# Moving the per-row sum of the top weight matrix from the Vector engine to accumulating Scalar-engine copies

A Trainium2 kernel in raw Bass, reviewed for correctness before it was run.

## The reference

~~~python
import numpy as np
import jax
import jax.numpy as jnp
def _softmax(x, axis=-1):
    return jax.nn.softmax(x, axis=axis)
def _gelu(x):
    return jax.nn.gelu(x, approximate=True)
def _silu(x):
    return jax.nn.silu(x)
def _sigmoid(x):
    return jax.nn.sigmoid(x)
def _layernorm(x, axis=-1, eps=1e-05):
    m = jnp.mean(x, axis=axis, keepdims=True)
    v = jnp.var(x, axis=axis, keepdims=True)
    return (x - m) / jnp.sqrt(v + eps)
def _scatter_add(tgt, idx, src, axis=0):
    return tgt.at[idx].add(src)
def _segment_sum(src, seg, n):
    return jax.ops.segment_sum(src, seg, n)
kernel_name = 'mk_rec_standalone_d1_rec_r8_e3ab16'
def setup_inputs(seed: int=0):
    np.random.seed(seed)
    _w = jnp.asarray
    def _rec_inputs():
        import jax
        import jax.numpy as jnp
        _rk = jax.random.key(seed)
        r_dense_features = -0.00338568 + 1.0005 * jax.random.normal(jax.random.fold_in(_rk, 1), (2048, 13), jnp.float32)
        r_sparse_features = jnp.stack([jax.random.randint(jax.random.fold_in(jax.random.fold_in(_rk, 2), 0), (2048,), 2, 12500, jnp.int32), jax.random.randint(jax.random.fold_in(jax.random.fold_in(_rk, 2), 1), (2048,), 1, 99999, jnp.int32), jax.random.randint(jax.random.fold_in(jax.random.fold_in(_rk, 2), 2), (2048,), 0, 12500, jnp.int32), jax.random.randint(jax.random.fold_in(jax.random.fold_in(_rk, 2), 3), (2048,), 5, 12500, jnp.int32), jax.random.randint(jax.random.fold_in(jax.random.fold_in(_rk, 2), 4), (2048,), 20, 99993, jnp.int32), jax.random.randint(jax.random.fold_in(jax.random.fold_in(_rk, 2), 5), (2048,), 0, 99993, jnp.int32), jax.random.randint(jax.random.fold_in(jax.random.fold_in(_rk, 2), 6), (2048,), 2, 99999, jnp.int32), jax.random.randint(jax.random.fold_in(jax.random.fold_in(_rk, 2), 7), (2048,), 2, 99995, jnp.int32), jax.random.randint(jax.random.fold_in(jax.random.fold_in(_rk, 2), 8), (2048,), 0, 99999, jnp.int32), jax.random.randint(jax.random.fold_in(jax.random.fold_in(_rk, 2), 9), (2048,), 2, 99986, jnp.int32), jax.random.randint(jax.random.fold_in(jax.random.fold_in(_rk, 2), 10), (2048,), 4, 99999, jnp.int32), jax.random.randint(jax.random.fold_in(jax.random.fold_in(_rk, 2), 11), (2048,), 15, 99999, jnp.int32), jax.random.randint(jax.random.fold_in(jax.random.fold_in(_rk, 2), 12), (2048,), 0, 99989, jnp.int32), jax.random.randint(jax.random.fold_in(jax.random.fold_in(_rk, 2), 13), (2048,), 5, 99990, jnp.int32), jax.random.randint(jax.random.fold_in(jax.random.fold_in(_rk, 2), 14), (2048,), 2, 99996, jnp.int32), jax.random.randint(jax.random.fold_in(jax.random.fold_in(_rk, 2), 15), (2048,), 3, 99994, jnp.int32), jax.random.randint(jax.random.fold_in(jax.random.fold_in(_rk, 2), 16), (2048,), 0, 99998, jnp.int32), jax.random.randint(jax.random.fold_in(jax.random.fold_in(_rk, 2), 17), (2048,), 13, 99998, jnp.int32), jax.random.randint(jax.random.fold_in(jax.random.fold_in(_rk, 2), 18), (2048,), 10, 12498, jnp.int32), jax.random.randint(jax.random.fold_in(jax.random.fold_in(_rk, 2), 19), (2048,), 0, 99999, jnp.int32), jax.random.randint(jax.random.fold_in(jax.random.fold_in(_rk, 2), 20), (2048,), 0, 99995, jnp.int32), jax.random.randint(jax.random.fold_in(jax.random.fold_in(_rk, 2), 21), (2048,), 1, 99998, jnp.int32), jax.random.randint(jax.random.fold_in(jax.random.fold_in(_rk, 2), 22), (2048,), 1, 99997, jnp.int32), jax.random.randint(jax.random.fold_in(jax.random.fold_in(_rk, 2), 23), (2048,), 2, 99989, jnp.int32), jax.random.randint(jax.random.fold_in(jax.random.fold_in(_rk, 2), 24), (2048,), 6, 12500, jnp.int32), jax.random.randint(jax.random.fold_in(jax.random.fold_in(_rk, 2), 25), (2048,), 2, 99995, jnp.int32)], axis=1)
        return (r_dense_features, r_sparse_features)
    r_dense_features, r_sparse_features = _rec_inputs()
    def _L0_rec_setup():
        import jax, jax.numpy as jnp
        import numpy as np
        NUM_TABLES = 26
        VOCAB = 12500
        EMBED_DIM = 64
        N_DENSE = 13
        LN_BOT = 64
        LN_TOP = 256
        BATCH = 2048
        key = jax.random.key(seed)
        ks = jax.random.split(key, 7)
        dense_features = jax.random.normal(ks[0], (BATCH, N_DENSE), dtype=jnp.float32)
        sparse_features = jax.random.randint(ks[1], (BATCH, NUM_TABLES), 0, VOCAB, dtype=jnp.int32)
        tables = jax.random.normal(ks[2], (NUM_TABLES, VOCAB, EMBED_DIM), dtype=jnp.float32) * 0.01
        W_bot = jax.random.normal(ks[3], (N_DENSE, LN_BOT), dtype=jnp.float32) * 0.1
        b_bot = jnp.zeros((LN_BOT,), dtype=jnp.float32)
        top_in = NUM_TABLES * EMBED_DIM + LN_BOT
        W_top = jax.random.normal(ks[4], (top_in, LN_TOP), dtype=jnp.float32) * 0.02
        b_top = jnp.zeros((LN_TOP,), dtype=jnp.float32)
        return {'dense_features': dense_features, 'sparse_features': sparse_features, 'tables': tables, 'W_bot': W_bot, 'b_bot': b_bot, 'W_top': W_top, 'b_top': b_top}
    _L0_rec_all = _L0_rec_setup()
    _L0_rec_in = {k: v for k, v in _L0_rec_all.items() if k in ('tables', 'W_bot', 'b_bot', 'W_top', 'b_top')}
    del _L0_rec_all
    return {'r_dense_features': r_dense_features, 'r_sparse_features': r_sparse_features, 'L0_rec_tables': _L0_rec_in['tables'], 'L0_rec_W_bot': _L0_rec_in['W_bot'], 'L0_rec_b_bot': _L0_rec_in['b_bot'], 'L0_rec_W_top': _L0_rec_in['W_top'], 'L0_rec_b_top': _L0_rec_in['b_top']}
def reference(r_dense_features, r_sparse_features, L0_rec_tables, L0_rec_W_bot, L0_rec_b_bot, L0_rec_W_top, L0_rec_b_top):
    import jax
    import jax.numpy as jnp
    def _L0_rec_ref(dense_features, sparse_features, tables, W_bot, b_bot, W_top, b_top):
        import jax, jax.numpy as jnp
        import numpy as np
        NUM_TABLES = 26
        VOCAB = 12500
        EMBED_DIM = 64
        N_DENSE = 13
        LN_BOT = 64
        LN_TOP = 256
        BATCH = 2048
        B = dense_features.shape[0]
        emb = jax.vmap(lambda tab, idx: tab[idx], in_axes=(0, 1))(tables, sparse_features)
        sparse_vec = jnp.transpose(emb, (1, 0, 2)).reshape(B, NUM_TABLES * EMBED_DIM)
        dense_vec = dense_features @ W_bot + b_bot
        z = jnp.concatenate([sparse_vec, dense_vec], axis=1)
        top = z @ W_top + b_top
        out = jax.nn.sigmoid(jnp.mean(top, axis=1))
        return out
    y = _L0_rec_ref(r_dense_features, r_sparse_features, L0_rec_tables, L0_rec_W_bot, L0_rec_b_bot, L0_rec_W_top, L0_rec_b_top)
    return y
_drawn_inputs = setup_inputs
def setup_inputs(seed=0):
    import zlib
    import numpy as np
    out = dict(_drawn_inputs(seed))
    spreads = {'L0_rec_b_bot': (0.0, 2.0), 'L0_rec_b_top': (0.0, 2.0)}
    factors = {'r_dense_features': 8.0, 'L0_rec_tables': 58.214, 'L0_rec_W_bot': 8.0, 'L0_rec_W_top': 8.0}
    for name, (base, spread) in spreads.items():
        noise = np.random.default_rng([zlib.crc32(name.encode()), seed]).standard_normal(out[name].shape)
        drawn = base * np.exp(spread * noise) if base else spread * noise
        out[name] = jnp.asarray(drawn.astype(out[name].dtype))
    for name, factor in factors.items():
        out[name] = (out[name] * factor).astype(out[name].dtype)
    return out
~~~

## The kernel before

This version passed the check below.

~~~python
from contextlib import ExitStack
import concourse.bass as bass
from concourse import mybir
P = 128
F32 = mybir.dt.float32
I32 = mybir.dt.int32
U32 = mybir.dt.uint32
ALU = mybir.AluOpType
ACT = mybir.ActivationFunctionType
AX = mybir.AxisListType
SLOTS = 8
RING = 4
SPANS = (8, 4, 2, 1)
ROW_BITS = 14
J_BITS = 5
NOTHING = float(1 << 20)
NO_KEY = float(1 << 22)
def recommender_head(nc, dense, sparse, tables, w_bot_t, b_bot, w_top, b_top, out):
    T, VOCAB, D = tables.shape
    B, NF = dense.shape
    NTOP = w_top.shape[1]
    J = B // P
    L = J * T
    OWN = RING * SLOTS
    MAX_ROUNDS = L // SLOTS
    LAST = VOCAB - 1
    TPAD = 32
    QUADS = P // TPAD
    HALVES = SLOTS // QUADS
    FIRST = 2
    TP = T // 2
    DC = NF + 1
    MIN_FULL = 2 * RING
    LAST_ROUND = RING
    IDLE = float(((T - 1) << ROW_BITS) + LAST)
    assert B % P == 0 and D == 64 and T % 2 == 0 and T <= TPAD and L % SLOTS == 0
    assert FIRST * J >= SLOTS
    assert VOCAB < 1 << ROW_BITS and J < (1 << J_BITS) - 1
    assert T << (ROW_BITS + J_BITS) <= 1 << 24 and NOTHING > 2 * IDLE
    assert MAX_ROUNDS - 1 - RING < (sum(SPANS) + 1) * RING and 3 * NOTHING < NO_KEY
    table_rows = tables.rearrange("t v d -> (t v) d")
    with ExitStack() as ctx:
        def sb(name, shape, dt=F32):
            return ctx.enter_context(nc.sbuf_tensor(name, shape, dt))
        def psum(name, shape):
            return ctx.enter_context(nc.psum_tensor(name, shape, F32))
        def sem(name):
            return ctx.enter_context(nc.semaphore(name))
        idx = sb("idx", [P, J, T], I32)
        dense_sb = sb("dense_sb", [P, J, NF])
        wt_sb = sb("wt_sb", [P, TP, NTOP])
        wd_sb = sb("wd_sb", [D, NTOP])
        last_rows = sb("last_rows", [T, D])
        wbot_sb = sb("wbot_sb", [D, DC])
        btop_sb = sb("btop_sb", [D, NTOP // D])
        iota_t = sb("iota_t", [P, TPAD])
        iota_j = sb("iota_j", [P, 2, J])
        iota_col = sb("iota_col", [P, P])
        iota_row = sb("iota_row", [P, 1])
        iota_slot = sb("iota_slot", [P, SLOTS])
        j_part = sb("j_part", [P, J])
        ident = sb("ident", [P, P])
        ones = sb("ones", [P, P])
        key_base = sb("key_base", [P, J, T])
        wrap = sb("wrap", [P, J, T])
        row = sb("row", [P, J, T])
        key_all = sb("key_all", [P, J, T])
        keys_row = sb("keys_row", [P, 2 * L + SLOTS])
        keys = keys_row[:, 0:2 * L].rearrange("p (o j t) -> p o j t", o=2, j=J)
        at_last = sb("at_last", [P, J, T])
        partner_last = sb("partner_last", [P, J, T])
        n_last = sb("n_last", [P, 2])
        missed = sb("missed", [P, 1])
        n_last_all = sb("n_last_all", [P, 1])
        n_minus = sb("n_minus", [P, 1])
        n_own = sb("n_own", [P, 1])
        mix = sb("mix", [P, 1])
        diag = sb("diag", [P, 3, P])
        greater = sb("greater", [P, P])
        rank = sb("rank", [P, 1])
        pair = sb("pair", [P, P])
        pair_mix = sb("pair_mix", [P, P])
        mix_partner = sb("mix_partner", [P, 1])
        mix_int = sb("mix_int", [P, 1], U32)
        n_partner = sb("n_partner", [P, 1], U32)
        n_partner_f = sb("n_partner_f", [P, 1])
        own_1 = sb("own_1", [P, 1])
        own_slots = sb("own_slots", [P, 1])
        pair_sum = sb("pair_sum", [P, 1], I32)
        pair_mean_f = sb("pair_mean_f", [P, 1])
        pair_mean = sb("pair_mean", [P, 1], I32)
        n_slots_f = sb("n_slots_f", [P, 1])
        n_slots = sb("n_slots", [P, 1], I32)
        from_partner = sb("from_partner", [P, 1])
        quota = sb("quota", [P, 1])
        left = sb("left", [P, SLOTS])
        n_less_1 = sb("n_less_1", [P, 1], I32)
        last_index = sb("last_index", [P, 1], I32)
        last_slots = sb("last_slots", [P, 1])
        in_use = sb("in_use", [P, SLOTS])
        no_keys = sb("no_keys", [P, SLOTS])
        kept = sb("kept", [P, SLOTS])
        taken = sb("taken", [P, SLOTS])
        last_dots = sb("last_dots", [P, SLOTS])
        for_partner = sb("for_partner", [P, 1])
        pair_less_own = sb("pair_less_own", [P, P])
        goes_to = sb("goes_to", [P, P])
        end_j = sb("end_j", [P, J])
        end_sum = sb("end_sum", [P, J])
        top = sb("top", [P, RING + 1, SLOTS])
        size = sb("size", [P, RING + 1, SLOTS])
        code = sb("code", [P, RING + 1, SLOTS], I32)
        tab_row = sb("tab_row", [P, RING + 1, SLOTS], I32)
        tab = sb("tab", [P, RING + 1, SLOTS], I32)
        j_code = sb("j_code", [P, RING + 1, SLOTS], I32)
        side = sb("side", [P, RING + 1, SLOTS])
        j_side = sb("j_side", [P, RING + 1, SLOTS])
        j_of = sb("j_of", [P, RING + 1, SLOTS])
        flat = sb("flat", [P, RING + 1, SLOTS], U32)
        got = sb("got", [P, RING + 1, SLOTS, D])
        is_tab = sb("is_tab", [P, RING + 1, SLOTS, TPAD])
        is_j = sb("is_j", [P, RING + 1, 2 * J, SLOTS])
        is_tab_t = sb("is_tab_t", [P, 3, HALVES, P])
        products = sb("products", [P, SLOTS, D])
        dots = sb("dots", [P, SLOTS])
        by_j = sb("by_j", [P, 2 * J, SLOTS])
        round_sum = sb("round_sum", [P, 2 * J])
        acc = sb("acc", [P, 2 * J])
        wsum = sb("wsum", [P, TP])
        wdsum = sb("wdsum", [D, 1])
        w_cols = sb("w_cols", [D, QUADS, TPAD])
        w_diag = sb("w_diag", [P, QUADS, D])
        w_dense = sb("w_dense", [D, 1])
        bsum = sb("bsum", [D, 1])
        prods = sb("prods", [D, T + DC])
        coef = sb("coef", [P, T + DC])
        last_part = sb("last_part", [P, J, T])
        dense_part = sb("dense_part", [P, J, NF])
        last_sum = sb("last_sum", [P, J])
        dense_sum = sb("dense_sum", [P, J])
        warm = sb("warm", [1, 1])
        prob = sb("prob", [P, J])
        ps_turn = psum("ps_turn", [P, 2, 512])
        ps_wsel = psum("ps_wsel", [P, 2, SLOTS, D])
        ps_pair = psum("ps_pair", [P, 4, P])
        ps_partner = psum("ps_partner", [P, SLOTS, D])
        ps_w = psum("ps_w", [P, 3, P])
        ps_coef = psum("ps_coef", [P, 2, 256])
        idx_in = sem("idx_in")
        weights_in = sem("weights_in")
        small_in = sem("small_in")
        iotas_ready = sem("iotas_ready")
        vec = sem("vec")
        vec_pick = sem("vec_pick")
        vec_sum = sem("vec_sum")
        consts_ready = sem("consts_ready")
        diag_ready = sem("diag_ready")
        spread = sem("spread")
        pair_ready = sem("pair_ready")
        partner_rows = sem("partner_rows")
        slots_ready = sem("slots_ready")
        wsum_ready = sem("wsum_ready")
        w_moved = sem("w_moved")
        w_cols_ready = sem("w_cols_ready")
        w_in_rows = sem("w_in_rows")
        w_ready = sem("w_ready")
        rows_turned = sem("rows_turned")
        prods_ready = sem("prods_ready")
        coef_ready = sem("coef_ready")
        flat_ready = sem("flat_ready")
        gathered = [sem(f"gathered{b}") for b in range(RING)]
        masks_ready = sem("masks_ready")
        turned = sem("turned")
        copied = sem("copied")
        selected = sem("selected")
        used = sem("used")
        logit_ready = sem("logit_ready")
        prob_ready = sem("prob_ready")
        stored = sem("stored")
        vec_last = sem("vec_last")
        last_flat_ready = sem("last_flat_ready")
        last_masks_ready = sem("last_masks_ready")
        last_turned = sem("last_turned")
        last_copied = sem("last_copied")
        last_selected = sem("last_selected")
        last_gathered = [sem(f"last_gathered{s}") for s in range(SLOTS)]
        vec_tail = sem("vec_tail")
        end_ready = sem("end_ready")
        their_rows = ps_partner[:, :, :].rearrange("p s d -> p (s d)")[:, 0:L]
        block = ctx.enter_context(nc.Block())
        NSUM = 4
        NPICK_OWN = 8
        NPICK = 12
        def ring_turns(eng, full, one_round):
            rounds_left = eng.alloc_register("rounds_left")
            eng.reg_alu(rounds_left, full - RING, MIN_FULL - RING, op=ALU.max)
            more = eng.snap(rounds_left, min_val=MIN_FULL - RING, max_val=MAX_ROUNDS - 1 - RING)
            for span in SPANS:
                made = eng.snap(more // (RING * 2 * span) * (2 * span), min_val=0, max_val=sum(SPANS))
                with eng.If(made * RING + span * RING <= more):
                    with eng.Fori(0, span) as one:
                        turn = eng.snap(made + one + 1, min_val=1, max_val=sum(SPANS))
                        for h in range(RING):
                            one_round(turn, h, True)
            whole = eng.snap(more // RING, min_val=0, max_val=sum(SPANS))
            def rest(h):
                with eng.If(whole * RING + h < more):
                    one_round(eng.snap(whole + 1, min_val=1, max_val=sum(SPANS) + 1), h, False)
                    if h + 2 < RING:
                        rest(h + 1)
            rest(0)
        def load_slots(eng):
            eng.wait_ge(slots_ready, 1)
            n = eng.value_load(n_slots[0:1, 0:1], min_val=MIN_FULL * SLOTS + 1, max_val=L)
            full_rounds = eng.alloc_register("full_rounds")
            eng.reg_alu(full_rounds, (n - 1) // SLOTS, MIN_FULL, op=ALU.max)
            full = eng.snap(full_rounds, min_val=MIN_FULL, max_val=MAX_ROUNDS - 1)
            return full, eng.snap(n - full * SLOTS, min_val=1, max_val=SLOTS)
        def later_last_slots(eng, in_last, one_slot, s=1):
            with eng.If(in_last > s):
                one_slot(s)
                if s + 1 < SLOTS:
                    later_last_slots(eng, in_last, one_slot, s + 1)
        @block.sync
        def _(sp):
            sp.dma_start(idx[:, :, :], sparse.rearrange("(p j) t -> p j t", p=P)).then_inc(idx_in, 16)
            sp.dma_start(wt_sb[:, :, :], w_top[0:T * D, :].rearrange("(c q) n -> q c n", q=P)).then_inc(weights_in, 16)
            sp.dma_start(wd_sb[:, :], w_top[T * D:T * D + D, :]).then_inc(weights_in, 16)
            sp.wait_ge(prob_ready, 1)
            sp.dma_start(out.rearrange("(p j) -> p j", p=P), prob[:, :]).then_inc(stored, 16)
            sp.wait_ge(stored, 16)
        @block.gpsimd
        def _(pool):
            def iota(tile, pattern, base=0, per_partition=0):
                pool.iota(tile, pattern, base=base, channel_multiplier=per_partition,
                          allow_small_or_imprecise_dtypes=True).then_inc(iotas_ready, 1)
            iota(iota_t[:, :], [[1, TPAD]])
            iota(iota_j[:, 0, :], [[1, J]], base=1)
            iota(iota_j[:, 1, :], [[-1, J]], base=-1)
            iota(iota_col[:, :], [[1, P]])
            iota(iota_row[:, :], [[0, 1]], per_partition=1)
            iota(iota_slot[:, :], [[-1, SLOTS]], base=-OWN)
            due = pool.alloc_register("due")
            pool.reg_mov(due, 1)
            def gather(b, s):
                pool.indirect_dma_start(
                    got[:, b, s, :], None, table_rows,
                    bass.IndirectOffsetOnAxis(ap=flat[:, b, s:s + 1], axis=0),
                ).then_inc(gathered[b], 16)
            for b in range(RING):
                pool.wait_ge(flat_ready, b + 1)
                for s in range(SLOTS):
                    gather(b, s)
            full, in_last = load_slots(pool)
            pool.reg_mov(due, RING + 1)
            def gather_round(turn, b, followed):
                pool.wait_ge(flat_ready, due)
                pool.reg_add(due, due, 1)
                for s in range(SLOTS):
                    gather(b, s)
            ring_turns(pool, full, gather_round)
            def gather_last(s):
                pool.indirect_dma_start(
                    got[:, LAST_ROUND, s, :], None, table_rows,
                    bass.IndirectOffsetOnAxis(ap=flat[:, LAST_ROUND, s:s + 1], axis=0),
                ).then_inc(last_gathered[s], 16)
            were_due = pool.alloc_register("were_due")
            were_full = pool.alloc_register("were_full")
            pool.reg_alu(were_due, due, 1, op=ALU.subtract)
            pool.reg_alu(were_full, were_due, MIN_FULL, op=ALU.max)
            pool.wait_ge(flat_ready, were_full)
            pool.wait_ge(last_flat_ready, 1)
            later_last_slots(pool, in_last, gather_last)
            gather_last(0)
        @block.scalar
        def _(act):
            act.dma_start(dense_sb[:, :, :], dense.rearrange("(p j) f -> p j f", p=P)).then_inc(small_in, 16)
            act.dma_start(last_rows[:, :], tables[:, LAST, :]).then_inc(small_in, 16)
            act.dma_start(wbot_sb[:, 0:NF], w_bot_t).then_inc(small_in, 16)
            act.dma_start(wbot_sb[:, NF:DC], b_bot.rearrange("(d o) -> d o", o=1)).then_inc(small_in, 16)
            act.dma_start(btop_sb[:, :], b_top.rearrange("(d n) -> d n", d=D)).then_inc(small_in, 16)
            act.wait_ge(consts_ready, 1)
            act.activation(warm[:, :], warm[:, :], ACT.Sigmoid)
            def copy_turned(r, q):
                act.wait_ge(turned, r + 1)
                act.activation(is_tab_t[:, q, :, :], ps_turn[:, q, 0:HALVES * P].rearrange("p (k c) -> p k c", k=HALVES),
                               ACT.Copy).then_inc(copied, 1)
            for r in range(RING):
                if r >= 2:
                    act.wait_ge(selected, r - 1)
                copy_turned(r, r % 2)
            full, _ = load_slots(act)
            def copy_round(turn, h, followed):
                act.wait_ge(selected, turn * RING + (h - 1))
                copy_turned(turn * RING + h, h % 2)
            ring_turns(act, full, copy_round)
            act.wait_ge(last_turned, 1)
            act.activation(is_tab_t[:, 2, :, :], ps_coef[:, 1, :].rearrange("p (k c) -> p k c", k=HALVES),
                           ACT.Copy).then_inc(last_copied, 1)
            act.wait_ge(logit_ready, 1)
            act.activation(prob[:, :], ps_pair[:, 3, 0:J], ACT.Sigmoid).then_inc(prob_ready, 1)
        @block.tensor
        def _(pe):
            def spread_diag(k):
                pe.wait_ge(diag_ready, k + 1)
                pe.matmul(ps_pair[:, k, :], ones[:, :], diag[:, k, :], start=True, stop=True).then_inc(spread, 1)
            pe.wait_ge(consts_ready, 1)
            spread_diag(0)
            spread_diag(1)
            pe.wait_ge(pair_ready, 1)
            pe.matmul(their_rows, pair[:, :], row[:, :, :], start=True, stop=True).then_inc(partner_rows, 1)
            spread_diag(2)
            pe.wait_ge(small_in, 16 * 5)
            pe.transpose(ps_w[0:D, 2, 0:T], last_rows[:, :], ident[0:T, 0:T]).then_inc(rows_turned, 1)
            pe.wait_ge(wsum_ready, 1)
            pe.matmul(ps_w[0:D, 0, 0:TP], ident[:, 0:D], wsum[:, :], start=True, stop=True)
            pe.matmul(ps_w[0:D, 0, TP:2 * TP], ident[:, D:2 * D], wsum[:, :], start=True, stop=True).then_inc(w_moved, 1)
            pe.wait_ge(w_cols_ready, 2)
            pe.matmul(ps_w[:, 1, 0:D], w_cols[:, :, :], ident[0:D, 0:D], start=True, stop=True).then_inc(w_in_rows, 1)
            pe.wait_ge(prods_ready, 1)
            pe.matmul(ps_coef[:, 0, 0:T + DC], ones[0:D, :], prods[:, :], start=True, stop=True).then_inc(coef_ready, 1)
            def turn_mask(r, b, q):
                pe.wait_ge(masks_ready, r + 1)
                for k in range(HALVES):
                    mm = pe.transpose(ps_turn[:, q, k * P:(k + 1) * P], is_tab[:, b, k * QUADS:(k + 1) * QUADS, :],
                                      ident[:, :])
                mm.then_inc(turned, 1)
            def select(r, q):
                pe.wait_ge(copied, r + 1)
                for k in range(HALVES):
                    mm = pe.matmul(ps_wsel[:, q, k * QUADS:(k + 1) * QUADS, :], is_tab_t[:, q, k, :], w_diag[:, :, :],
                                   start=True, stop=True)
                mm.then_inc(selected, 1)
            pe.wait_ge(w_ready, QUADS)
            for r in range(RING):
                turn_mask(r, r, r % 2)
                if r >= 2:
                    pe.wait_ge(used, r - 1)
                select(r, r % 2)
            full, in_last = load_slots(pe)
            def select_round(turn, h, followed):
                turn_mask(turn * RING + h, h, h % 2)
                pe.wait_ge(used, turn * RING + (h - 1))
                select(turn * RING + h, h % 2)
            ring_turns(pe, full, select_round)
            pe.wait_ge(last_masks_ready, 1)
            for k in range(HALVES):
                mm = pe.transpose(ps_coef[:, 1, k * P:(k + 1) * P], is_tab[:, LAST_ROUND, k * QUADS:(k + 1) * QUADS, :],
                                  ident[:, :])
            mm.then_inc(last_turned, 1)
            pe.wait_ge(last_copied, 1)
            for k in range(HALVES):
                mm = pe.matmul(ps_partner[:, k * QUADS:(k + 1) * QUADS, :], is_tab_t[:, 2, k, :], w_diag[:, :, :],
                               start=True, stop=True)
            mm.then_inc(last_selected, 1)
            tail_steps = pe.alloc_register("tail_steps")
            pe.wait_ge(vec_sum, full * NSUM)
            pe.reg_alu(tail_steps, in_last * 2 - 1, 1, op=ALU.max)
            pe.wait_ge(vec_tail, tail_steps)
            pe.matmul(ps_pair[:, 3, 0:J], ident[:, :], acc[:, 0:J], start=True, stop=False)
            pe.matmul(ps_pair[:, 3, 0:J], pair[:, :], acc[:, J:2 * J], start=False, stop=False)
            pe.wait_ge(end_ready, 2)
            pe.matmul(ps_pair[:, 3, 0:J], goes_to[:, :], end_sum[:, :], start=False, stop=True).then_inc(logit_ready, 1)
        @block.vector
        def _(v):
            v.memset(ones[:, :], 1.0).then_inc(vec, 1)
            v.memset(w_diag[:, :, :], 0.0).then_inc(vec, 1)
            v.memset(w_cols[:, :, :], 0.0).then_inc(vec, 1)
            v.memset(acc[:, :], 0.0).then_inc(vec, 1)
            v.memset(warm[:, :], 1.0).then_inc(vec, 1)
            v.wait_ge(iotas_ready, 3)
            v.tensor_scalar(j_part[:, :], iota_j[:, 0, :], 1.0 / (1 << J_BITS), None, ALU.mult).then_inc(vec, 1)
            v.wait_ge(vec, 6)
            v.scalar_tensor_tensor(out=key_base[:, :, :], in0=iota_t[:, None, 0:T].broadcast_to([P, J, T]),
                                   scalar=float(1 << ROW_BITS), in1=j_part[:, :, None].broadcast_to([P, J, T]),
                                   op0=ALU.mult, op1=ALU.add).then_inc(vec, 1)
            v.wait_ge(iotas_ready, 5)
            v.tensor_scalar(ident[:, :], iota_col[:, :], iota_row[:, :], None, ALU.is_equal).then_inc(consts_ready, 1)
            def read_keys(before, t0, t1, nth):
                t = slice(t0, t1)
                v.tensor_scalar(wrap[:, :, t], idx[:, :, t], 0.0, float(VOCAB), ALU.is_lt, ALU.mult).then_inc(vec, 1)
                v.wait_ge(vec, before + 1)
                v.scalar_tensor_tensor(out=row[:, :, t], in0=idx[:, :, t], scalar=float(LAST), in1=wrap[:, :, t],
                                       op0=ALU.min, op1=ALU.add).then_inc(vec, 1)
                v.wait_ge(vec, before + 2)
                v.tensor_scalar(at_last[:, :, t], row[:, :, t], float(LAST), 0.0, ALU.is_ge, ALU.add,
                                accum_out=n_last[:, nth:nth + 1]).then_inc(vec, 1)
                v.scalar_tensor_tensor(out=key_all[:, :, t], in0=row[:, :, t], scalar=0.0, in1=key_base[:, :, t],
                                       op0=ALU.max, op1=ALU.add).then_inc(vec, 1)
                v.wait_ge(vec, before + 4)
                v.scalar_tensor_tensor(out=keys[:, 0, :, t], in0=at_last[:, :, t], scalar=-NOTHING, in1=key_all[:, :, t],
                                       op0=ALU.mult, op1=ALU.add).then_inc(vec, 1)
            def pick(before, b, candidates, partners):
                is_last = b == LAST_ROUND
                vec_pick, flat_ready, masks_ready = pick_sems[is_last]
                v.max(top[:, b, :], candidates).then_inc(vec_pick, 1)
                v.wait_ge(vec_pick, before + 1)
                if partners:
                    v.scalar_tensor_tensor(out=size[:, b, :], in0=top[:, b, :], scalar=-1.0, in1=top[:, b, :],
                                           op0=ALU.mult, op1=ALU.max).then_inc(vec_pick, 1)
                    before += 1
                    v.wait_ge(vec_pick, before + 1)
                    v.tensor_scalar(code[:, b, :], size[:, b, :], IDLE, float(1 << J_BITS), ALU.min,
                                    ALU.mult).then_inc(vec_pick, 1)
                else:
                    v.tensor_scalar(code[:, b, :], top[:, b, :], 0.0, float(1 << J_BITS), ALU.max,
                                    ALU.mult).then_inc(vec_pick, 1)
                v.wait_ge(vec_pick, before + 2)
                v.tensor_scalar(tab[:, b, :], code[:, b, :], ROW_BITS + J_BITS, None,
                                ALU.logical_shift_right).then_inc(vec_pick, 1)
                v.tensor_scalar(tab_row[:, b, :], code[:, b, :], J_BITS, None,
                                ALU.logical_shift_right).then_inc(vec_pick, 1)
                v.wait_ge(vec_pick, before + 4)
                v.scalar_tensor_tensor(out=flat[:, b, :], in0=tab[:, b, :], scalar=float(VOCAB - (1 << ROW_BITS)),
                                       in1=tab_row[:, b, :], op0=ALU.mult, op1=ALU.add).then_inc(flat_ready, 1)
                v.tensor_tensor(is_tab[:, b, :, :], tab[:, b, :, None].broadcast_to([P, SLOTS, TPAD]),
                                iota_t[:, None, :].broadcast_to([P, SLOTS, TPAD]), ALU.is_equal).then_inc(masks_ready, 1)
                if is_last:
                    v.tensor_tensor(kept[:, :], top[:, b, :], in_use[:, :], ALU.mult).then_inc(vec, 1)
                    v.wait_ge(vec, 58)
                    v.tensor_tensor(taken[:, :], kept[:, :], no_keys[:, :], ALU.add).then_inc(vec, 1)
                    v.wait_ge(vec, 59)
                    v.match_replace(keys_row[:, :], taken[:, :], keys_row[:, :], -NOTHING).then_inc(vec_pick, 1)
                else:
                    v.match_replace(candidates, top[:, b, :], candidates, -NOTHING).then_inc(vec_pick, 1)
                v.tensor_scalar(j_code[:, b, :], code[:, b, :], (1 << J_BITS) - 1, None,
                                ALU.bitwise_and).then_inc(vec_pick, 1)
                if partners:
                    v.tensor_scalar(side[:, b, :], top[:, b, :], 0.0, -2.0, ALU.is_lt, ALU.mult).then_inc(vec_pick, 1)
                    v.wait_ge(vec_pick, before + 7)
                    v.scalar_tensor_tensor(out=j_side[:, b, :], in0=side[:, b, :], scalar=1.0, in1=j_code[:, b, :],
                                           op0=ALU.add, op1=ALU.mult).then_inc(vec_pick, 1)
                    v.wait_ge(vec_pick, before + 8)
                    v.scalar_tensor_tensor(out=j_of[:, b, :], in0=left[:, :], scalar=0.0, in1=j_side[:, b, :],
                                           op0=ALU.is_gt, op1=ALU.mult).then_inc(vec_pick, 1)
                    v.tensor_scalar(left[:, :], left[:, :], last_slots[:, :] if is_last else float(SLOTS), None,
                                    ALU.subtract).then_inc(vec_pick, 1)
                    v.wait_ge(vec_pick, before + 9)
                else:
                    v.wait_ge(vec_pick, before + 6)
                    v.tensor_copy(j_of[:, b, :], j_code[:, b, :]).then_inc(vec_pick, 1)
                    v.wait_ge(vec_pick, before + 7)
                v.tensor_tensor(is_j[:, b, :, :], j_of[:, b, None, :].broadcast_to([P, 2 * J, SLOTS]),
                                iota_j[:, :, :].rearrange("p o j -> p (o j)")[:, :, None].broadcast_to([P, 2 * J, SLOTS]),
                                ALU.is_equal).then_inc(vec_pick, 1)
            pick_sems = {False: (vec_pick, flat_ready, masks_ready), True: (vec_last, last_flat_ready, last_masks_ready)}
            def add_up(r, picks, landed, b, q):
                before = r * NSUM
                v.wait_ge(vec_pick, picks)
                v.wait_ge(selected, r + 1)
                v.wait_ge(gathered[b], landed)
                v.tensor_tensor(products[:, :, :], got[:, b, :, :], ps_wsel[:, q, :, :], ALU.mult).then_inc(used, 1)
                v.wait_ge(used, r + 1)
                v.tensor_reduce(dots[:, :], products[:, :, :], AX.X, ALU.add).then_inc(vec_sum, 1)
                v.wait_ge(vec_sum, before + 1)
                v.tensor_tensor(by_j[:, :, :], is_j[:, b, :, :], dots[:, None, :].broadcast_to([P, 2 * J, SLOTS]),
                                ALU.mult).then_inc(vec_sum, 1)
                v.wait_ge(vec_sum, before + 2)
                v.tensor_reduce(round_sum[:, :], by_j[:, :, :], AX.X, ALU.add).then_inc(vec_sum, 1)
                v.wait_ge(vec_sum, before + 3)
                v.tensor_tensor(acc[:, :], acc[:, :], round_sum[:, :], ALU.add).then_inc(vec_sum, 1)
            own_keys = keys[:, 0, :, :].rearrange("p j t -> p (j t)")
            all_keys = keys[:, :, :, :].rearrange("p o j t -> p (o j t)")
            v.wait_ge(vec, 7)
            v.wait_ge(idx_in, 16)
            read_keys(7, T - FIRST, T, 0)
            v.wait_ge(vec, 12)
            pick(0, 0, keys[:, 0, :, T - FIRST:T], False)
            read_keys(12, 0, T - FIRST, 1)
            v.wait_ge(vec, 17)
            v.tensor_scalar(missed[:, :], n_last[:, 0:1], -float(FIRST * J - SLOTS), 0.0, ALU.add, ALU.max).then_inc(vec, 1)
            v.tensor_tensor(n_last_all[:, :], n_last[:, 0:1], n_last[:, 1:2], ALU.add).then_inc(vec, 1)
            v.wait_ge(vec, 19)
            v.tensor_tensor(n_minus[:, :], missed[:, :], n_last_all[:, :], ALU.subtract).then_inc(vec, 1)
            v.wait_ge(vec, 20)
            v.tensor_scalar(n_own[:, :], n_minus[:, :], float(L), None, ALU.add).then_inc(vec, 1)
            v.wait_ge(vec, 21)
            v.tensor_scalar(mix[:, :], n_own[:, :], float(P), iota_row[:, :], ALU.mult, ALU.add).then_inc(vec, 1)
            v.wait_ge(vec, 22)
            v.wait_ge(consts_ready, 1)
            v.tensor_scalar(diag[:, 0, :], ident[:, :], mix[:, :], None, ALU.mult).then_inc(diag_ready, 1)
            pick(NPICK_OWN, 1, own_keys, False)
            v.wait_ge(spread, 1)
            v.tensor_scalar(greater[:, :], ps_pair[:, 0, :], mix[:, :], 0.0, ALU.is_gt, ALU.add,
                            accum_out=rank[:, :]).then_inc(vec, 1)
            v.wait_ge(vec, 23)
            v.tensor_scalar(diag[:, 1, :], ident[:, :], rank[:, :], None, ALU.mult).then_inc(diag_ready, 1)
            pick(2 * NPICK_OWN, 2, own_keys, False)
            v.wait_ge(spread, 2)
            v.tensor_scalar(pair[:, :], ps_pair[:, 1, :], rank[:, :], float(P - 1), ALU.add,
                            ALU.is_equal).then_inc(pair_ready, 1)
            v.wait_ge(pair_ready, 1)
            v.tensor_tensor(pair_mix[:, :], pair[:, :], ps_pair[:, 0, :], ALU.mult).then_inc(vec, 1)
            v.wait_ge(vec, 24)
            v.tensor_reduce(mix_partner[:, :], pair_mix[:, :], AX.X, ALU.add).then_inc(vec, 1)
            v.wait_ge(vec, 25)
            v.tensor_copy(mix_int[:, :], mix_partner[:, :]).then_inc(vec, 1)
            v.wait_ge(vec, 26)
            v.tensor_scalar(n_partner[:, :], mix_int[:, :], P.bit_length() - 1, None,
                            ALU.logical_shift_right).then_inc(vec, 1)
            v.tensor_scalar(own_slots[:, :], n_own[:, :], float(OWN), None, ALU.max).then_inc(vec, 1)
            v.wait_ge(vec, 28)
            v.tensor_scalar(own_1[:, :], own_slots[:, :], 1.0, None, ALU.add).then_inc(vec, 1)
            v.tensor_copy(n_partner_f[:, :], n_partner[:, :]).then_inc(vec, 1)
            v.wait_ge(vec, 30)
            v.scalar_tensor_tensor(out=pair_sum[:, :], in0=n_partner_f[:, :], scalar=float(OWN), in1=own_1[:, :],
                                   op0=ALU.max, op1=ALU.add).then_inc(vec, 1)
            v.wait_ge(vec, 31)
            v.tensor_scalar(pair_mean[:, :], pair_sum[:, :], 1, None, ALU.logical_shift_right).then_inc(vec, 1)
            v.wait_ge(vec, 32)
            v.tensor_scalar(pair_mean_f[:, :], pair_mean[:, :], float(MIN_FULL * SLOTS + 1), None, ALU.max).then_inc(vec, 1)
            v.wait_ge(vec, 33)
            v.tensor_scalar(diag[:, 2, :], ident[:, :], pair_mean_f[:, :], None, ALU.mult).then_inc(diag_ready, 1)
            pick(3 * NPICK_OWN, 3, own_keys, False)
            v.wait_ge(spread, 3)
            v.tensor_reduce(n_slots_f[:, :], ps_pair[:, 2, :], AX.X, ALU.max).then_inc(vec, 1)
            v.wait_ge(vec, 34)
            v.tensor_copy(n_slots[:, :], n_slots_f[:, :]).then_inc(slots_ready, 1)
            v.tensor_scalar(from_partner[:, :], n_partner_f[:, :], n_slots_f[:, :], 0.0,
                            ALU.subtract, ALU.max).then_inc(vec, 1)
            v.wait_ge(vec, 35)
            v.tensor_scalar(quota[:, :], from_partner[:, :], own_slots[:, :], n_slots_f[:, :],
                            ALU.add, ALU.min).then_inc(vec, 1)
            v.wait_ge(vec, 36)
            v.wait_ge(iotas_ready, 6)
            v.tensor_scalar(left[:, :], iota_slot[:, :], quota[:, :], None, ALU.add).then_inc(vec, 1)
            v.wait_ge(weights_in, 32)
            v.tensor_reduce(wsum[:, :], wt_sb[:, :, :], AX.X, ALU.add).then_inc(wsum_ready, 1)
            v.tensor_reduce(wdsum[:, :], wd_sb[:, :], AX.X, ALU.add).then_inc(vec, 1)
            v.wait_ge(small_in, 16 * 5)
            v.tensor_reduce(bsum[:, :], btop_sb[:, :], AX.X, ALU.add).then_inc(vec, 1)
            v.wait_ge(vec, 38)
            v.tensor_scalar(w_dense[:, :], wdsum[:, :], 1.0 / NTOP, None, ALU.mult).then_inc(vec, 1)
            v.wait_ge(w_moved, 1)
            for o in range(2):
                v.tensor_scalar(w_cols[:, :, o:T:2], ps_w[0:D, 0, None, o * TP:(o + 1) * TP].broadcast_to([D, QUADS, TP]),
                                1.0 / NTOP, None, ALU.mult).then_inc(w_cols_ready, 1)
            v.wait_ge(vec, 40)
            v.tensor_scalar(prods[:, T:T + DC], wbot_sb[:, :], w_dense[:, :], None, ALU.mult).then_inc(vec, 1)
            v.wait_ge(w_in_rows, 1)
            for k in range(QUADS):
                own = slice(k * TPAD, (k + 1) * TPAD)
                v.tensor_copy(w_diag[own, k, :], ps_w[own, 1, 0:D]).then_inc(w_ready, 1)
            v.wait_ge(rows_turned, 1)
            v.tensor_tensor(prods[:, 0:T], w_cols[:, 0, 0:T], ps_w[0:D, 2, 0:T], ALU.mult).then_inc(vec, 1)
            v.wait_ge(vec, 42)
            v.scalar_tensor_tensor(out=prods[:, T + NF:T + DC], in0=bsum[:, :], scalar=1.0 / NTOP,
                                   in1=prods[:, T + NF:T + DC], op0=ALU.mult, op1=ALU.add).then_inc(prods_ready, 1)
            v.wait_ge(partner_rows, 1)
            row_of = their_rows.rearrange("p (j t) -> p j t", j=J)
            v.scalar_tensor_tensor(out=key_all[:, :, :], in0=row_of, scalar=0.0, in1=key_base[:, :, :],
                                   op0=ALU.max, op1=ALU.add).then_inc(vec, 1)
            v.tensor_scalar(partner_last[:, :, :], row_of, float(LAST), None, ALU.is_ge).then_inc(vec, 1)
            v.wait_ge(vec, 44)
            v.scalar_tensor_tensor(out=keys[:, 1, :, :], in0=partner_last[:, :, :], scalar=-NOTHING, in1=key_all[:, :, :],
                                   op0=ALU.mult, op1=ALU.subtract).then_inc(vec, 1)
            v.wait_ge(coef_ready, 1)
            v.tensor_copy(coef[:, :], ps_coef[:, 0, 0:T + DC]).then_inc(vec, 1)
            v.wait_ge(vec, 46)
            v.tensor_tensor(last_part[:, :, :], at_last[:, :, :], coef[:, None, 0:T].broadcast_to([P, J, T]),
                            ALU.mult).then_inc(vec, 1)
            v.tensor_tensor(dense_part[:, :, :], dense_sb[:, :, :], coef[:, None, T:T + NF].broadcast_to([P, J, NF]),
                            ALU.mult).then_inc(vec, 1)
            v.wait_ge(vec, 48)
            v.tensor_reduce(last_sum[:, :], last_part[:, :, :], AX.X, ALU.add).then_inc(vec, 1)
            v.tensor_reduce(dense_sum[:, :], dense_part[:, :, :], AX.X, ALU.add).then_inc(vec, 1)
            v.wait_ge(vec, 50)
            v.scalar_tensor_tensor(out=acc[:, 0:J], in0=dense_sum[:, :], scalar=coef[:, T + NF:T + DC], in1=last_sum[:, :],
                                   op0=ALU.add, op1=ALU.add).then_inc(vec, 1)
            v.wait_ge(vec, 51)
            for r in range(RING):
                add_up(r, (r + 1) * NPICK_OWN, SLOTS * 16, r, r % 2)
                pick(RING * NPICK_OWN + r * NPICK, r, all_keys, True)
            v.memset(keys_row[:, 2 * L:2 * L + SLOTS], -NO_KEY).then_inc(vec, 1)
            v.tensor_scalar(n_less_1[:, :], n_slots_f[:, :], -1.0, None, ALU.add).then_inc(vec, 1)
            v.wait_ge(vec, 53)
            v.tensor_scalar(last_index[:, :], n_less_1[:, :], SLOTS - 1, None, ALU.bitwise_and).then_inc(vec, 1)
            v.wait_ge(vec, 54)
            v.tensor_scalar(last_slots[:, :], last_index[:, :], 1.0, None, ALU.add).then_inc(vec, 1)
            v.wait_ge(vec, 55)
            v.tensor_scalar(in_use[:, :], iota_slot[:, :], last_slots[:, :], -float(OWN), ALU.add, ALU.is_gt).then_inc(vec, 1)
            v.wait_ge(vec, 56)
            v.tensor_scalar(no_keys[:, :], in_use[:, :], -1.0, NO_KEY, ALU.add, ALU.mult).then_inc(vec, 1)
            pick(0, LAST_ROUND, all_keys, True)
            v.wait_ge(vec_last, NPICK)
            v.tensor_scalar(for_partner[:, :], side[:, LAST_ROUND, 0:1], -0.5, None, ALU.mult).then_inc(vec, 1)
            v.tensor_tensor(pair_less_own[:, :], pair[:, :], ident[:, :], ALU.subtract).then_inc(vec, 1)
            v.wait_ge(vec, 61)
            v.scalar_tensor_tensor(out=goes_to[:, :], in0=pair_less_own[:, :], scalar=for_partner[:, :], in1=ident[:, :],
                                   op0=ALU.mult, op1=ALU.add).then_inc(vec_tail, 1)
            v.tensor_tensor(end_j[:, :], is_j[:, LAST_ROUND, 0:J, 0], is_j[:, LAST_ROUND, J:2 * J, 0],
                            ALU.add).then_inc(vec, 1)
            full, in_last = load_slots(v)
            def sum_round(turn, h, followed):
                r = turn * RING + h
                picked_before = RING * NPICK_OWN + (r - RING) * NPICK
                add_up(r, picked_before + NPICK, turn * (SLOTS * 16) + SLOTS * 16, h, h % 2)
                if followed:
                    with v.If(r + RING < full):
                        pick(picked_before + RING * NPICK, h, all_keys, True)
            ring_turns(v, full, sum_round)
            def dot_last(s):
                v.wait_ge(last_gathered[s], 16)
                return v.scalar_tensor_tensor(out=products[:, s, :], in0=got[:, LAST_ROUND, s, :], scalar=1.0,
                                              in1=ps_partner[:, s, :], op0=ALU.mult, op1=ALU.mult,
                                              accum_out=last_dots[:, s:s + 1])
            def sum_last(s):
                dot_last(s).then_inc(vec_tail, 1)
                v.wait_ge(vec_tail, 2 * s)
                v.scalar_tensor_tensor(out=acc[:, :], in0=is_j[:, LAST_ROUND, :, s], scalar=last_dots[:, s:s + 1],
                                       in1=acc[:, :], op0=ALU.mult, op1=ALU.add).then_inc(vec_tail, 1)
            v.wait_ge(last_selected, 1)
            v.wait_ge(vec_sum, full * NSUM)
            v.wait_ge(vec, 62)
            later_last_slots(v, in_last, sum_last)
            dot_last(0).then_inc(end_ready, 1)
            v.wait_ge(end_ready, 1)
            v.tensor_scalar(end_sum[:, :], end_j[:, :], last_dots[:, 0:1], None, ALU.mult).then_inc(end_ready, 1)
def kernel(**inputs):
    import numpy as _np
    import concourse.bacc as _bacc
    from concourse import mybir as _mybir
    from concourse.bass_utils import run_bass_kernel_spmd as _run
    nc = _bacc.Bacc("TRN2", target_bir_lowering=False, num_devices=1)
    given = {
        "dense": inputs["r_dense_features"],
        "sparse": inputs["r_sparse_features"],
        "tables": inputs["L0_rec_tables"],
        "w_bot_t": _np.ascontiguousarray(_np.asarray(inputs["L0_rec_W_bot"]).T),
        "b_bot": inputs["L0_rec_b_bot"],
        "w_top": inputs["L0_rec_W_top"],
        "b_top": inputs["L0_rec_b_top"],
    }
    arrays, args = {}, []
    for name, a in given.items():
        a = _np.ascontiguousarray(a)
        arrays[f"in_{name}"] = a
        args.append(nc.dram_tensor(f"in_{name}", a.shape, _mybir.dt.from_np(a.dtype), kind="ExternalInput").ap())
    batch = arrays["in_dense"].shape[0]
    args.append(nc.dram_tensor("out_prob", (batch,), _mybir.dt.float32, kind="ExternalOutput").ap())
    recommender_head(nc, *args)
    r = _run(nc, [arrays], core_ids=[0])
    return r.results[0]["out_prob"]
~~~

## The change

The row sums of `w_top` took one long Vector reduction over `wt_sb`, on the engine that also picks keys and adds up rounds. The change gives that work to the Scalar engine, which is idle early on. It makes one `Copy` activation per 128-row block, with `accum_out` writing one column of `wsum` and the copied data going to a two-row scratch tile. The Tensor engine now waits for all `TP` columns before it moves the sums.

~~~diff
--- before.py
+++ after.py
@@ -126,8 +126,9 @@
         by_j = sb("by_j", [P, 2 * J, SLOTS])
         round_sum = sb("round_sum", [P, 2 * J])
         acc = sb("acc", [P, 2 * J])
         wsum = sb("wsum", [P, TP])
+        w_copy = sb("w_copy", [P, 2, NTOP])
         wdsum = sb("wdsum", [D, 1])
         w_cols = sb("w_cols", [D, QUADS, TPAD])
         w_diag = sb("w_diag", [P, QUADS, D])
         w_dense = sb("w_dense", [D, 1])
@@ -280,8 +281,11 @@
             act.dma_start(wbot_sb[:, NF:DC], b_bot.rearrange("(d o) -> d o", o=1)).then_inc(small_in, 16)
             act.dma_start(btop_sb[:, :], b_top.rearrange("(d n) -> d n", d=D)).then_inc(small_in, 16)
             act.wait_ge(consts_ready, 1)
             act.activation(warm[:, :], warm[:, :], ACT.Sigmoid)
+            act.wait_ge(weights_in, 32)
+            for c in range(TP):
+                act.activation(w_copy[:, c % 2, :], wt_sb[:, c, :], ACT.Copy, accum_out=wsum[:, c:c + 1]).then_inc(wsum_ready, 1)
             def copy_turned(r, q):
                 act.wait_ge(turned, r + 1)
                 act.activation(is_tab_t[:, q, :, :], ps_turn[:, q, 0:HALVES * P].rearrange("p (k c) -> p k c", k=HALVES),
                                ACT.Copy).then_inc(copied, 1)
@@ -311,9 +315,9 @@
             pe.matmul(their_rows, pair[:, :], row[:, :, :], start=True, stop=True).then_inc(partner_rows, 1)
             spread_diag(2)
             pe.wait_ge(small_in, 16 * 5)
             pe.transpose(ps_w[0:D, 2, 0:T], last_rows[:, :], ident[0:T, 0:T]).then_inc(rows_turned, 1)
-            pe.wait_ge(wsum_ready, 1)
+            pe.wait_ge(wsum_ready, TP)
             pe.matmul(ps_w[0:D, 0, 0:TP], ident[:, 0:D], wsum[:, :], start=True, stop=True)
             pe.matmul(ps_w[0:D, 0, TP:2 * TP], ident[:, D:2 * D], wsum[:, :], start=True, stop=True).then_inc(w_moved, 1)
             pe.wait_ge(w_cols_ready, 2)
             pe.matmul(ps_w[:, 1, 0:D], w_cols[:, :, :], ident[0:D, 0:D], start=True, stop=True).then_inc(w_in_rows, 1)
@@ -524,9 +528,8 @@
             v.wait_ge(vec, 36)
             v.wait_ge(iotas_ready, 6)
             v.tensor_scalar(left[:, :], iota_slot[:, :], quota[:, :], None, ALU.add).then_inc(vec, 1)
             v.wait_ge(weights_in, 32)
-            v.tensor_reduce(wsum[:, :], wt_sb[:, :, :], AX.X, ALU.add).then_inc(wsum_ready, 1)
             v.tensor_reduce(wdsum[:, :], wd_sb[:, :], AX.X, ALU.add).then_inc(vec, 1)
             v.wait_ge(small_in, 16 * 5)
             v.tensor_reduce(bsum[:, :], btop_sb[:, :], AX.X, ALU.add).then_inc(vec, 1)
             v.wait_ge(vec, 38)
~~~

## The check

The check is the build for the chip, then a run in the instruction-level simulator with its race detector on. The run must end, and the outputs must be finite and agree with the reference within bounds. The ways it can end:

A. it passes
B. a data race: two accesses to the same memory (SBUF, PSUM or DRAM) that nothing orders, a PSUM bank conflict among them
C. a semaphore race: a wait that different increments can meet, or an increment or clear that is not ordered with a wait and can change what the wait sees
D. deadlock or hang: instructions wait on each other for ever, whether the build finds the cycle, the simulator stops, or the run times out
E. NaN or inf turns up in an output or on the way
F. wrong values: finite, but they differ from the reference by more than the check allows
G. a read of memory that was never written or still holds another tile's data, or an access out of bounds
H. the build refuses the kernel: no space, an operand or instruction that the hardware rules do not allow, or a check of the builder such as low-precision accumulation
I. the chip stops the program with an error

## The review, before the run

Sizes: T = 26, TP = 13, NTOP = 256, J = 16.

**`w_copy`, the least trusted place.** The thirteen activations write `w_copy[:, c % 2, :]`. Trips c and c + 2 therefore write the same 1 KiB row, with no `act.wait_ge(wsum_ready, ...)` between them. Nobody reads the tile, so this is purely write after write on one engine, and no value depends on it. The question is whether the race detector objects.

The old code, which passed, gives partial evidence. In `pick`, `j_of` reads `left[:, :]` and the very next Vector instruction overwrites `left`, with no wait between. Write after read is therefore accepted for these two instructions.

The following `v.wait_ge(vec_pick, before + 9)` means "`j_of` is done" only if same-engine increments arrive in order. The accepted model thus includes in-order completion, under which the two scratch writes are ordered too. The final `ps_pair[:, 3, 0:J]` matmuls also write one region back to back, though as PE accumulation. No Vector or Scalar write-after-write pair without a wait exists in the old code, so this is not fully closed.

**`wsum`.** Each activation writes its own column `wsum[:, c:c + 1]`, for c = 0 to 12, so all 13 columns are written and none overlap. The only reader is PE, after `pe.wait_ge(wsum_ready, TP)`. There are 13 increments, all from Scalar, and the old Vector increment is gone. The threshold is met only when the last activation completes. No other wait uses this semaphore.

**`wt_sb`.** Scalar reads it after `act.wait_ge(weights_in, 32)`. Two DMAs add 16 each, so 32 means both have landed. Vector keeps its own wait of 32 before reading `wd_sb`. Nobody overwrites `wt_sb`.

**Ordering lost with the Vector increment.** PE used to learn of Vector progress through `wsum_ready`.
- `ident` is covered by `pe.wait_ge(consts_ready, 1)`.
- `w_cols`, including its memset, is covered by `w_cols_ready` >= 2.
- `prods` is covered by `prods_ready`, and `w_diag` by `w_ready` >= 4.

**PSUM bank of `ps_w`.** It takes 1536 bytes, one bank. Vector reads slot 0 after `w_moved`, and PE's next write there waits for `w_cols_ready` 2. Vector reads slots 1 and 2 after `w_in_rows`, and PE writes there no more. Scalar never touches the bank. The earlier PE schedule cannot create an overlap.

**Vector counts.** The removed reduction incremented `wsum_ready`, not `vec`. `left` is 37, `wdsum` 38, `bsum` 39 and `w_dense` 40, so the waits for 38 and 40 keep their meaning.

**Deadlock.** Scalar's new wait depends only on two SP DMAs issued without waits. Scalar then reaches `copy_turned`, while PE gets its 13 increments without needing any copy. There is no cycle.

**Build and space.** `w_copy` adds 2 KiB per partition to roughly 70 KiB. Fp32 operands, a [P, 256] input and a [P, 1] accumulator are ordinary for an activation. The Trainium skill's page "ScalarE activation tables: per-element evaluation and per-set limits" says the accumulator adds fp32 results along the free dimension, and `Copy` is already used here.

**Numerics.** Each column is still the fp32 sum of 256 values, in possibly another order. The 1/NTOP scale is still applied at `w_cols`. The column layout [P, TP] is unchanged, so both `ident` half-moves see the same matrix. `wsum` needs no memset if the accumulator output overwrites, which is how the Vector `accum_out` targets `n_last` and `rank` are already used.

Chances: A 0.63, B 0.29, C 0.01, D 0.01, E 0.01, F 0.02, G 0.01, H 0.02, I 0.00.

Forecast: A

## The result

The version failed with a data race.

~~~text
RaceCondition: Single-core race (core 0)
WRITE(w_copy) without proper synchronization with prior op WRITE(w_copy) which is Activation instruction #7, but this WRITE is only synchronized with Activation instructions through #0.
Prior Instruction I-842 : ACT Activation wait:S[weights_in]>=32 out=[dt.float32@w_copy_set:[[512, 128], [1, 256]], dt.float32@wsum_set:[[13, 128], [1, 1]]] in=[dt.float32@wt_sb_set:[[3328, 128], [1, 256]], 0, 1, 0] func=ActivationFunctionType.Copy  update:S[wsum_ready]++1
Current Instruction I-844 : ACT Activation out=[dt.float32@w_copy_set:[[512, 128], [1, 256]], dt.float32@wsum_set+2:[[13, 128], [1, 1]]] in=[dt.float32@wt_sb_set+512:[[3328, 128], [1, 256]], 0, 1, 0] func=ActivationFunctionType.Copy  update:S[wsum_ready]++1
~~~

## The repair

A later version passed the same check. Against the failing version:

~~~diff
--- before.py
+++ after.py
@@ -127,7 +127,7 @@
         round_sum = sb("round_sum", [P, 2 * J])
         acc = sb("acc", [P, 2 * J])
         wsum = sb("wsum", [P, TP])
-        w_copy = sb("w_copy", [P, 2, NTOP])
+        w_copy = sb("w_copy", [P, TP, NTOP])
         wdsum = sb("wdsum", [D, 1])
         w_cols = sb("w_cols", [D, QUADS, TPAD])
         w_diag = sb("w_diag", [P, QUADS, D])
@@ -284,7 +284,7 @@
             act.activation(warm[:, :], warm[:, :], ACT.Sigmoid)
             act.wait_ge(weights_in, 32)
             for c in range(TP):
-                act.activation(w_copy[:, c % 2, :], wt_sb[:, c, :], ACT.Copy, accum_out=wsum[:, c:c + 1]).then_inc(wsum_ready, 1)
+                act.activation(w_copy[:, c, :], wt_sb[:, c, :], ACT.Copy, accum_out=wsum[:, c:c + 1]).then_inc(wsum_ready, 1)
             def copy_turned(r, q):
                 act.wait_ge(turned, r + 1)
                 act.activation(is_tab_t[:, q, :, :], ps_turn[:, q, 0:HALVES * P].rearrange("p (k c) -> p k c", k=HALVES),
~~~

## Which parts matter

Each of these was run through the same check:

- only the part of the repair at lines 130 to 130 (from `w_copy = sb("w_copy", [P, 2, NTOP])`) of the failing version: failed with a data race, as before
- only the part of the repair at lines 287 to 287 (from `act.activation(w_copy[:, c % 2, :], wt_sb[:, c, :], ACT.Copy, accum_ou`) of the failing version: was refused by the build ("IndexError: index 2 for dimension 1 is out of range [0, 2) for [128, 2, 256]. Note bass does not support negative indexing. /   line 644, in kernel: recommender_head(nc, *args) /   line 276, in recommender_head: @block.scalar")

## Why

The fault is one line:

`act.activation(w_copy[:, c % 2, :], wt_sb[:, c, :], ACT.Copy, accum_out=wsum[:, c:c + 1]).then_inc(wsum_ready, 1)`

The scratch tile has two rows, from `w_copy = sb("w_copy", [P, 2, NTOP])`, and the loop makes `TP` = 13 trips. Trips 0, 2, 4 and so on all write row 0, and trips 1, 3, 5 and so on all write row 1. The loop body holds no wait. `act.wait_ge(weights_in, 32)` stands before the loop and concerns only the DMAs. Each trip does increment `wsum_ready`, but only the Tensor engine waits on it, in `pe.wait_ge(wsum_ready, TP)`. Up to the end of this loop the Scalar engine observes the completion of none of its own activations.

The tool's message can be read back to trips. The prior instruction has outputs at the start of `w_copy_set` and `wsum_set`, its input at the start of `wt_sb_set`, and the wait on `weights_in`. That is c = 0. The current instruction writes the start of `w_copy_set` again, has `wsum_set+2`, and reads at `wt_sb_set+512`, which is 2 × 256. That is c = 2, the first trip that comes back to a used row. The two are separated by one trip, c = 1, which carries no wait. The clause "only synchronized with Activation instructions through #0" fits this: at c = 2 no wait on the Scalar engine has covered any earlier activation of that engine. Being issued in program order on one engine did not count as ordering for two writes of the same bytes.

The message prints the other operands of each activation but complains only of `w_copy`. The `wsum` columns are disjoint, and `wt_sb` is only read.

The repair has two lines, and both are needed.

- `act.activation(w_copy[:, c, :], ...)` gives every trip its own row, so no two activations write the same bytes. This is what removes the race. Alone it was refused with "IndexError: index 2 for dimension 1 is out of range [0, 2) for [128, 2, 256]", because the tile still had two rows.
- `w_copy = sb("w_copy", [P, TP, NTOP])` provides the thirteen rows. Alone it failed with a data race as before, since `c % 2` still used only rows 0 and 1.

Together they cure the fault: the overlapping writes no longer exist. The price is space, 13 × 256 × 4 = 13312 bytes per partition in place of 2048.

Another way would keep two rows and put `act.wait_ge(wsum_ready, c - 1)` before each activation from c = 2 on. The row's last writer is trip c − 2, whose increment is number c − 1. This is not run.

The moved reduction, the new count in `pe.wait_ge(wsum_ready, TP)` and the deleted Vector line have no part in the fault. Apart from the row of `w_copy` that each activation writes, they stand unchanged in the version that passed.

The evidence does not settle how the tool numbers instructions. Counting the five `dma_start` calls and the `warm` activation first would make c = 0 the seventh, which agrees with #7, but nothing shown confirms that this is its scheme.

## On a chip

By the code, the result would not suffer: nothing reads `w_copy`, so it does not matter which of two writes to a row lands last, and the `wsum` columns do not overlap. The order in which two such Scalar writes land on a chip is settled by nothing shown, so as far as the code tells, only the checker objects.

## The review in hindsight

The review found the right line, named it the least trusted, argued itself most of the way out of it, and gave letter B 0.29 against 0.63 for A. The step that went wrong is: "The accepted model thus includes in-order completion, under which the two scratch writes are ordered too."

Its evidence was of other kinds. The `left` pair is a read followed by a write. The `vec_pick` count is a wait that relies on increments arriving in order, but it is still a wait. Neither shows that two writes with no wait at all are accepted. The review leaned on them for that, though it did call the point "not fully closed".

The review then wrote that no Vector or Scalar write-after-write pair without a wait exists in the old code. That left the inference without an example. The same engine held a loop to compare: `copy_turned` also rotates over two slots of `is_tab_t`, and from the third trip on the code has `act.wait_ge(selected, r - 1)`. That wait is needed for the Tensor engine's reads in any case, but it goes through the Tensor engine's `pe.wait_ge(copied, r + 1)` and so also covers the Scalar engine's own earlier write. The new loop rotates over two slots and has no counterpart.

The checks of `wsum`, `wt_sb`, the `vec` counts, the PSUM bank and deadlock agree with the repaired version passing.

## What to carry to other kernels

In hand-synchronised code, a scratch output that nobody reads still counts as a write to the race detector. When a loop rotates over n slots, look at trip n and ask which wait on that engine covers the write made at trip 0; program order on one engine was not accepted here for write after write. An increment orders nothing for an engine that does not wait on it, directly or through another engine that did, so look for that wait, or for a slot of its own for each trip. An accepted read-then-write pair is no evidence for a write-then-write pair.
